# A change to a kernel

A Trainium2 kernel in Tile for eight cores. Each change is traced through the code before it is run; then its result is given, and at the end why.

## The inputs

From the reference program:

~~~python
kernel_name = 'mk_conv_seq_d1_conv_nchw512_be1c3b'
_drawn_inputs = setup_float32
def setup_float32(seed: int = 0):
    np.random.seed(seed)
    _w = jnp.asarray
    def _rec_inputs():
        import jax
        import jax.numpy as jnp
        _gk = jax.random.key(0)
        x = 7.22e-05 + 1 * jax.random.normal(jax.random.fold_in(_gk, 1), (16, 512, 32, 32), jnp.float32)
        return x
    x = _rec_inputs()
    def _L0_conv_setup():
        import jax, jax.numpy as jnp
        import numpy as np
        EPS_W = 0.0001
        EPS_PIX = 1e-08
        B_CONTRIB = 0.3
        def normalize_weight(w, eps=EPS_W):
            O = w.shape[0]
            fan_in = w.size // O
            wf = w.reshape(O, fan_in)
            n = jnp.linalg.norm(wf, axis=1, keepdims=True)
            alpha = np.float32(np.sqrt(1.0 / fan_in, dtype=np.float32))
            return (wf / (eps + alpha * n)).reshape(w.shape)
        def pixnorm(x, eps=EPS_PIX):
            return x / jnp.sqrt(jnp.mean(x * x, axis=-1, keepdims=True) + eps)
        key = jax.random.key(0)
        k1, k2, k3 = jax.random.split(key, 3)
        B, C, H, W = (16, 512, 32, 32)
        x = jax.random.normal(k1, (B, C, H, W), dtype=jnp.float32)
        w_proj = jax.random.normal(k2, (3 * C, C, 1, 1), dtype=jnp.float32)
        w_out = jax.random.normal(k3, (C, C, 1, 1), dtype=jnp.float32)
        return {'x': x, 'w_proj': w_proj, 'w_out': w_out}
    _L0_conv_all = _L0_conv_setup()
    _L0_conv_in = {k: v for k, v in _L0_conv_all.items() if k in ('w_proj', 'w_out', )}
    del _L0_conv_all
    return {
        "x": x,
        "L0_conv_w_proj": _L0_conv_in["w_proj"],
        "L0_conv_w_out": _L0_conv_in["w_out"],
    }
def setup_float32(seed=0):
    import zlib
    import numpy as np
    out = dict(_drawn_inputs(seed))
    spreads = {}
    factors = {}
    for name, (base, spread) in spreads.items():
        noise = np.random.default_rng([zlib.crc32(name.encode()), seed]).standard_normal(out[name].shape)
        drawn = base * np.exp(spread * noise) if base else spread * noise
        out[name] = jnp.asarray(drawn.astype(out[name].dtype))
    for name, factor in factors.items():
        out[name] = (out[name] * factor).astype(out[name].dtype)
    return out
def setup_inputs():
    return {k: jnp.asarray(v).astype(jnp.bfloat16) for k, v in setup_float32(0).items()}
~~~

## The kernel

This version passes the check below.

~~~python
import heapq
import math
from collections import deque
from concourse import mybir, bass
from concourse.libnrt import PhysicalAddress, get_dma_mask_from_physical, logical_to_physical_core_id
from concourse.masks import make_identity
BF = mybir.dt.bfloat16
F32 = mybir.dt.float32
ACT = mybir.ActivationFunctionType
ALU = mybir.AluOpType
ET = mybir.EngineType
AX = mybir.AxisListType
NB, CT, NP, NQ, N = 2, 4, 4, 4, 1024
WIN, NST, NMM = 2, 2, 4
HOR, SLACK, BAL, YU, AU, AS, TU, VU, OU = 9.0, 1600.0, 5000.0, 2.2, 6.0, 0.4, 2.5, 1.6, 2.6
ORDER = [(0, p, q) for p in range(2) for q in range(NQ)]
ORDER += [(0, p, q) for p in range(2, NP) for q in range(2)]
ORDER += [(0, 2, 2), (0, 2, 3), (1, 0, 0), (0, 3, 2), (1, 1, 0), (0, 3, 3), (1, 0, 1), (1, 2, 0), (1, 3, 0)]
ORDER += [(1, p, 1) for p in range(1, NP)] + [(1, p, q) for q in range(2, NQ) for p in range(NP)]
EPS_W, EPS_PIX, B_C = 1e-4, 1e-8, 0.3
SAFE = 160.0
A_C = 1.0 - B_C
DIV = math.sqrt(A_C * A_C + B_C * B_C)
def input_shard_spec():
    return {"x": (("core_a", "core_b", "hbm"), None, None, None)}
def kernel(tc, ins, outs):
    nc = tc.nc
    x, wp, wo, out = ins["x"], ins["L0_conv_w_proj"], ins["L0_conv_w_out"], outs[0]
    PE, V, S, G = nc.tensor, nc.vector, nc.scalar, nc.gpsimd
    xv = x[:, :, :, :].rearrange("b (t p) h w -> b p t (h w)", p=128)
    ov = out[:, :, :, :].rearrange("b (t p) h w -> b t p (h w)", p=128)
    ovr = out[:, :, :, :].rearrange("(r b) c h w -> b r c (h w)", b=NB)
    wpv = wp[:, :, :, :].rearrange("(p e t d) c u v -> e d p t (c u v)", p=NP, e=2, t=3, d=64)
    wov = wo[:, :, :, :].rearrange("(t p) c u v -> p t (c u v)", p=128)
    events = [(0, 0, 4, 0, 512), (0, 0, 4, 512, 512), (1, 0, 4, 0, 256), (1, 0, 4, 256, 256), (1, 0, 4, 512, 256),
              (1, 0, 2, 768, 256), (1, 2, 2, 768, 256)]
    from contextlib import ExitStack
    with ExitStack() as es:
        pool = lambda name, bufs, **k: es.enter_context(tc.tile_pool(name=name, bufs=bufs, **k))
        cp = pool("const", 1)
        dp = pool("dram", 1, space=bass.MemoryType.DRAM)
        wk = pool("work", 3)
        qkp = pool("qk", 8)
        ppool = pool("probs", 4)
        ps_s = pool("ps_s", NST, space=bass.MemoryType.PSUM)
        ps_m = pool("ps_m", NMM, space=bass.MemoryType.PSUM)
        land = [dp.tile([7, nt, 128, nf], BF, name=f"land{i}") for i, (b, t0, nt, f0, nf) in enumerate(events)]
        es.enter_context(tc.manual_schedule(engines={ET.PE, ET.Pool, ET.DVE, ET.Activation, ET.SP}))
        wr = cp.tile([128, NP, 3, 512], BF, name="wr")
        wor = cp.tile([128, CT, 512], BF, name="wor")
        xs = [cp.tile([128, CT, N], BF, name=f"x{b}") for b in range(NB)]
        for e, q in ((0, nc.sync), (1, nc.scalar)):
            q.dma_start(out=wr[e * 64:e * 64 + 64, 0], in_=wpv[e][:, 0])
        for f, q in ((0, nc.sync), (512, nc.scalar)):
            q.dma_start(out=xs[0][:, :, f:f + 512], in_=xv[0][:, :, f:f + 512])
        for p in range(1, NP):
            for e in range(2):
                nc.sync.dma_start(out=wr[e * 64:e * 64 + 64, p], in_=wpv[e][:, p])
        space = [(wr[:].rearrange("p a b c -> p (a b c)"), 0, range(4)), (wor[:].rearrange("p a b -> p (a b)"), 0, range(4, 7))]
        ys = []
        for flat, o, which in space:
            for n in which:
                nt, nf = events[n][2], events[n][4]
                ys.append(flat[:, o:o + nt * nf].rearrange("p (t f) -> p t f", t=nt))
                o += nt * nf
        ident = cp.tile([128, 128], BF, name="ident")
        make_identity(nc, ident[:])
        epsc = cp.tile([128, 1], F32, name="epsc")
        G.memset(epsc[:], EPS_PIX)
        S.preload_act_table_set("natural_log_exp_and_others")
        warm = cp.tile([128, 512], BF, name="warm")
        V.memset(warm[:], 0.0)
        pw = ps_s.tile([128, 2, 2, 256], F32, name="st")
        for i in range(18):
            PE.matmul(pw[:, i % 2].rearrange("p a b -> p (a b)"), warm[:, 0:128], warm[:], start=True, stop=True)
        ev, seq = [], [0]
        free, ready = dict(ACT=0.0, DVE=0.0, POOL=0.0), dict(ACT=[], DVE=[], POOL=[])
        done, mm, nm = {}, [0.0] * NMM, [0]
        def push(t, chain):
            if chain:
                seq[0] += 1
                heapq.heappush(ev, (t, seq[0], chain))
        def drain_events(t):
            while True:
                best = (ev[0][0], "") if ev else (1e30, "")
                for eng, q in ready.items():
                    while q and q[0][3][0] is None:
                        heapq.heappop(q)
                    if q:
                        best = min(best, (max(free[eng], q[0][4]), eng)) if len(q) == 1 else \
                            min(best, (max(free[eng], min(z[4] for z in q)), eng))
                if best[0] > t:
                    return
                if best[1] == "":
                    t0, _, chain = heapq.heappop(ev)
                    opts, mark = chain[0][:2]
                    if isinstance(opts, (int, float)):
                        push(t0 + opts, chain[1:])
                        continue
                    prio = chain[0][2] if len(chain[0]) > 2 else 1
                    box = [chain]
                    for o in opts:
                        seq[0] += 1
                        heapq.heappush(ready[o[0]], (prio, seq[0], o, box, t0))
                    continue
                now, eng = best
                prio, _, (_, dur, emit), box, t0 = heapq.heappop(ready[eng])
                chain, box[0] = box[0], None
                e = free[eng] = max(now, t0) + dur
                emit()
                if chain[0][1] is not None:
                    chain[0][1](e)
                push(e + 60, chain[1:])
        def dn(*name):
            return lambda e: done.__setitem__(name, e + 100)
        def fr(*name):
            k = nm[0] % NMM
            nm[0] += 1
            mm[k] = 1e17
            def mark(e):
                mm[k] = e + 60
                if name:
                    done[name] = e + 100
            return mark
        to_transpose = [3 * (NP - 1) + CT + 2 * NB * NP]
        cc_, waiting = [], []
        def dma_transpose(dst, src, counted=True):
            nc.sync.dma_start_transpose(out=dst, in_=src)
            if counted:
                to_transpose[0] -= 1
        def open_collective():
            cc_.append(es.enter_context(tc.collective(
                replica_groups=[list(range(8))], shared_outs=[l[:] for l in land], sems=len(events))))
        def opened(e):
            cc_.append(None)
            for n in waiting:
                start_send(n, e)
        def start_send(n, e):
            if len(cc_) < 2:
                waiting.append(n)
                return
            print("EVENT", n, e, flush=True)
            push(e + 60, [([("POOL", 500, lambda: send(n))], None), (8500 if n < 2 else 5500, None),
                          ([("POOL", 500, lambda: receive(n))], None)])
        wnorm = cp.tile([128, 16], F32, name="wnorm")
        wscale = cp.tile([128, 16], F32, name="wscale")
        wT = [cp.tile([128, CT, 384], BF, name=f"wT{p}") for p in range(NP)]
        woT = [cp.tile([128, CT, 128], BF, name=f"woT{c}") for c in range(CT)]
        def w_prep(srcs, col, mul, names, t0):
            n, left, ws_ = len(srcs), [len(srcs)], wscale[:, col:col + len(srcs)]
            def square(i, act):
                sq = wk.tile([128, 512], BF, name="wsa" if act else "wsv", bufs=1)
                acc = wnorm[:, col + i:col + i + 1]
                if act:
                    S.activation(sq[:], srcs[i], ACT.Square, accum_out=acc)
                else:
                    V.scalar_tensor_tensor(out=sq[:], in0=srcs[i], scalar=1.0, in1=srcs[i], op0=ALU.mult, op1=ALU.mult,
                                           accum_out=acc)
            def root():
                S.activation(ws_, wnorm[:, col:col + n], ACT.Ln)
                S.activation(ws_, ws_, ACT.Exp, scale=0.5)
            def inv():
                V.tensor_scalar(ws_, ws_, EPS_W * math.sqrt(512.0), 1.0 / mul, op0=ALU.add, op1=ALU.mult)
                V.reciprocal(ws_, ws_)
            def scale(i):
                scaled[names[i]] = wk.tile([128, 512], BF, name="ws", bufs=4)
                V.tensor_scalar(scaled[names[i]][:], srcs[i], wscale[:, col + i:col + i + 1], None, op0=ALU.mult)
            def last(e):
                left[0] -= 1
                if not left[0]:
                    push(e + 60, [([("ACT", 200, root)], None), ([("DVE", 200, inv)], None)] +
                         [([("DVE", 260, lambda i=i: scale(i))], lambda e, i=i: scaled_at(names[i], e)) for i in range(n)])
            for i in range(n):
                push(t0, [([("ACT", 620, lambda i=i: square(i, True)), ("DVE", 600, lambda i=i: square(i, False))], last)])
        scaled = {}
        def scaled_at(name, e):
            if name[:2] == ("w", 0):
                done[("s",) + name] = e + 100
                return
            dst = wT[name[1]][:, :, name[2] * 128:name[2] * 128 + 128] if name[0] == "w" else woT[name[1]][:]
            dma_transpose(dst, scaled[name][:])
            if name == ("w", 1, 2):
                nc.sync.dma_start(out=wor[:], in_=wov)
                nc.sync.dma_start(out=xs[1][:], in_=xv[1])
            done[name] = e + 2600
        def w_transpose(name, dst):
            pt = ps_m.tile([128, CT, 128], BF, name="pt", tag="mm")
            for c in range(CT):
                PE.transpose(pt[:, c, :], scaled[name][:, c * 128:c * 128 + 128], ident[:])
            return [([("DVE", 331, lambda: V.tensor_copy(dst, pt[:])), ("ACT", 500, lambda: S.copy(dst, pt[:]))], fr(*name), 0)]
        safe = [cp.tile([128, 32], BF, name=f"safe{b}") for b in range(NB)]
        for b in range(NB):
            G.memset(safe[b][:], 1.0)
        ones = cp.tile([128, 128], BF, name="ones")
        G.memset(ones[:], 1.0)
        bad = [cp.tile([1, 1], mybir.dt.int32, name=f"bad{b}") for b in range(NB)]
        keep = [cp.tile([128, 1], mybir.dt.uint8, name=f"keep{b}") for b in range(NB)]
        bad_reg = {}
        def flag(b):
            pf = ps_m.tile([128, 32], F32, name="pf", tag="mm")
            PE.matmul(pf[:], ones[:], safe[b][:], start=True, stop=True)
            def low():
                lo = wk.tile([128, 1], F32, name="lo")
                V.tensor_reduce(lo[:], pf[:], axis=AX.X, op=ALU.min)
                V.tensor_scalar(bad[b][:], lo[0:1, :], 127.5, None, op0=ALU.is_lt)
                V.tensor_scalar(keep[b][:], lo[:], 127.5, None, op0=ALU.is_ge)
            return [([("DVE", 200, low)], fr("F", b), 0)]
        def load_flag(b):
            bad_reg[b] = nc.values_load(bad[b][0:1, 0:1], engines=[ET.PE, ET.Activation, ET.DVE, ET.Pool, ET.SP])
            done["FL", b] = 0.0
            return []
        def guard(b):
            with tc.If(bad_reg[b] > 0):
                st = ps_m.tile([128, 512], F32, name="st", tag="mm")
                with tc.For_i(0, 8) as it:
                    for p in range(NP):
                        attention_with_max(b, p, it, st)
            done["G", b] = 0.0
            return [([("DVE", 300, lambda: None)], fr(), 0)]
        def attention_with_max(b, p, it, st):
            qkT, ve = qkv[b, p]["qkT"], qkv[b, p]["ve"]
            of = wk.tile([128, 128], BF, name="of", bufs=1)
            qf = wk.tile([128, 128], BF, name="qf", bufs=1)
            V.tensor_copy(qf[:], qkT[:, bass.ds(it, 1), 0, :].rearrange("c a n -> c (a n)"))
            for e in range(2):
                sl = slice(e * 64, e * 64 + 64)
                def rows(k):
                    PE.matmul(st[:], qf[sl, :], qkT[sl, 4 * k:4 * k + 4, 1, :], start=True, stop=True)
                mx = wk.tile([128, 8], F32, name="mx", bufs=1)
                for k in range(2):
                    rows(k)
                    V.tensor_reduce(mx[:, k:k + 1], st[:], axis=AX.X, op=ALU.max)
                V.tensor_tensor(mx[:, 2:3], mx[:, 0:1], mx[:, 1:2], op=ALU.max)
                V.tensor_scalar(mx[:, 3:4], mx[:, 2:3], -0.125, None, op0=ALU.mult)
                pr = wk.tile([128, 1024], BF, name="pr", bufs=1)
                prT = wk.tile([128, 2, 512], BF, name="prT", bufs=1)
                for k in range(2):
                    rows(k)
                    S.activation(pr[:, k * 512:k * 512 + 512], st[:], ACT.Exp, bias=mx[:, 3:4], scale=0.125,
                                 accum_out=mx[:, 4 + k:5 + k])
                for k in range(2):
                    for j in range(4):
                        PE.matmul(st[:, j * 128:j * 128 + 128], pr[:, k * 512 + j * 128:k * 512 + j * 128 + 128], ident[:],
                                  start=True, stop=True)
                    V.tensor_copy(prT[:, k, :], st[:])
                for j in range(8):
                    PE.matmul(st[:, 0:64], prT[:, j // 4, j % 4 * 128:j % 4 * 128 + 128], ve[:, j, e, 0:64],
                              start=j == 0, stop=j == 7)
                V.tensor_tensor(mx[:, 6:7], mx[:, 4:5], mx[:, 5:6], op=ALU.add)
                V.reciprocal(mx[:, 7:8], mx[:, 6:7])
                V.tensor_scalar(of[:, e * 64:e * 64 + 64], st[:, 0:64], mx[:, 7:8], None, op0=ALU.mult)
            PE.matmul(st[:, 0:128], of[:], ident[:], start=True, stop=True)
            V.tensor_copy(oT[b][:, p, bass.ds(it * 128, 128)], st[:, 0:128])
        qkv = {}
        def qkv_proj(b, p, t):
            if t == 0:
                d = dict(
                    raw=wk.tile([128, 8, 384], BF, name="raw", bufs=4), ve=qkp.tile([128, 8, 2, 65], BF, name="ve"),
                    qkT=qkp.tile([128, 8, 2, 128], BF, name="qkT"), ms=wk.tile([128, 8, 6], F32, name="ms"),
                    r=wk.tile([128, 8, 6], BF, name="r"), qkn=wk.tile([128, 8, 256], BF, name="qkn", bufs=3))
                qkv[b, p] = d
                G.memset(d["ve"][:, :, :, 64:65], 1.0)
            d = qkv[b, p]
            raw, ms, r = d["raw"], d["ms"], d["r"]
            pm = ps_m.tile([128, 384], F32, name="pm", tag="mm")
            for c in range(CT):
                PE.matmul(pm[:], xs[b][:, c, t * 128:t * 128 + 128], wT[p][:, c, :], start=c == 0, stop=c == CT - 1)
            chain = [([("DVE", 465, lambda: V.tensor_copy(raw[:, t, :], pm[:])),
                       ("ACT", 500, lambda: S.copy(raw[:, t, :], pm[:]))], fr(), 0)]
            if t % 2:
                two = raw[:, t - 1:t + 1, :]
                sq = [None]
                def square(act):
                    sq[0] = wk.tile([128, 2, 384], BF, name="sq")
                    if act:
                        S.activation(sq[0][:], two, ACT.Square)
                    else:
                        G.tensor_tensor(sq[0][:], two, two, op=ALU.mult)
                chain.append(([("ACT", 750, lambda: square(True)), ("POOL", 1600, lambda: square(False))], None))
                chain.append(([("DVE", 865, lambda: V.tensor_reduce(
                    ms[:, t - 1:t + 1, :], sq[0][:].rearrange("p t (s d) -> p t s d", d=64), axis=AX.X, op=ALU.add))],
                    dn("R", b, p, t)))
            if t % 4 == 3:
                hs = slice(t - 3, t + 1)
                rw = raw[:, hs, :].rearrange("p t (s d) -> p t s d", d=64)
                def root():
                    ln = wk.tile([128, 4, 6], F32, name="ln")
                    S.activation(ln[:], ms[:, hs, :], ACT.Ln, bias=epsc[:, 0:1], scale=1.0 / 64)
                    S.activation(r[:, hs, :], ln[:], ACT.Exp, scale=-0.5)
                def check():
                    c1 = wk.tile([128, 8, 4], F32, name="c1")
                    c2 = wk.tile([128, 8, 4], BF, name="c2")
                    G.tensor_tensor(c1[:], ms[:, :, 0:4], r[:, :, 0:4], op=ALU.mult)
                    G.tensor_tensor(c1[:], c1[:], r[:, :, 0:4], op=ALU.mult)
                    G.tensor_scalar(c2[:], c1[:], SAFE, None, op0=ALU.is_le)
                    G.tensor_tensor(safe[b][:], safe[b][:], c2[:].rearrange("p t s -> p (t s)"), op=ALU.mult)
                def qk_(eng):
                    eng.tensor_tensor(d["qkn"][:, hs, :].rearrange("p t (s d) -> p t s d", d=64), rw[:, :, 0:4, :],
                                      r[:, hs, 0:4].unsqueeze(3).to_broadcast([128, 4, 4, 64]), op=ALU.mult)
                def v_():
                    G.tensor_tensor(d["ve"][:, hs, :, 0:64], rw[:, :, 4:6, :],
                                    r[:, hs, 4:6].unsqueeze(3).to_broadcast([128, 4, 2, 64]), op=ALU.mult)
                chain.append(([("ACT", 400, root)], None if t < 7 else lambda e: push(e + 60, [([("POOL", 500, check)], dn("C", b, p))])))
                chain.append(([("POOL", 1900, lambda: qk_(G)), ("DVE", 1140, lambda: qk_(V))], lambda e: qk_at(b, p, t // 4, e)))
                chain.append(([("POOL", 1000, v_)], dn("V", b, p, t // 4)))
            return chain
        def qk_at(b, p, h, e):
            d = qkv[b, p]
            dma_transpose(d["qkT"][:, 4 * h:4 * h + 4].rearrange("c t s n -> c (t s) n"),
                          d["qkn"][:, 4 * h:4 * h + 4].rearrange("n t c -> n (t c)"))
            done["T", b, p, h] = e + 3200
            if not to_transpose[0]:
                push(e + 3200, [([("POOL", 500, open_collective)], opened)])
        probs = {}
        def scores(u, jj):
            b, p, q = u
            if jj == 0:
                probs[u] = ppool.tile([128, 4, 2, 2, 256], BF, name="P")
            qkT = qkv[b, p]["qkT"]
            st = ps_s.tile([128, 2, 2, 256], F32, name="st")
            for k in range(2):
                j = 2 * jj + k
                for e in range(2):
                    sl = slice(e * 64, e * 64 + 64)
                    PE.matmul(st[:, e, k, :], qkT[sl, j, 1, :], qkT[sl, 2 * q:2 * q + 2, 0, :],
                              start=True, stop=True)
            return st
        def exps(u, jj, st):
            S.activation(probs[u][:, jj], st[:], ACT.Exp, scale=0.125)
        oall = {}
        oT = [cp.tile([128, NP, N], BF, name=f"oT{b}") for b in range(NB)]
        po_ = {}
        def av(u, j0=0, j1=8):
            b, p, q = u
            P, ve = probs[u], qkv[b, p]["ve"]
            if j0 == 0:
                po_[u] = ps_m.tile([128, 2, 2, 65], F32, name="po", tag="mm"), fr("AV", u)
            po, mark = po_[u]
            for e in range(2):
                for i in range(2):
                    for j in range(j0, j1):
                        PE.matmul(po[:, i, e, :], P[:, j // 2, e, j % 2, i * 128:i * 128 + 128], ve[:, j, e, :],
                                  start=(j == 0 if j1 - j0 == 8 else j == e == i == 0),
                                  stop=(j == 7 if j1 - j0 == 8 else j == 7 and e == i == 1))
            if j1 < 8:
                return []
            def norm():
                oall[u] = wk.tile([128, 2, 2, 64], BF, name="oall", bufs=10)
                rl = wk.tile([128, 2, 2], F32, name="rl")
                V.reciprocal(rl[:], po[:, :, :, 64])
                V.tensor_tensor(oall[u][:], po[:, :, :, 0:64], rl[:].unsqueeze(3).to_broadcast([128, 2, 2, 64]), op=ALU.mult)
            return [([("DVE", 450, norm)], mark, 0)]
        def o_transpose(us):
            pt = ps_m.tile([128, len(us), 256], BF, name="pt", tag="mm")
            for k, u in enumerate(us):
                for i in range(2):
                    PE.transpose(pt[:, k, i * 128:i * 128 + 128], oall[u][:, i].rearrange("p e d -> p (e d)"), ident[:])
            b, p, q = us[0]
            if len(us) == 1:
                dst, src = oT[b][:, p, q * 256:q * 256 + 256], pt[:, 0, :]
            elif us[1][2] == q:
                dst, src = oT[b][:, p:p + 2, q * 256:q * 256 + 256], pt[:]
            else:
                dst, src = oT[b][:, p, q * 256:q * 256 + 512].rearrange("p (a f) -> p a f", a=2), pt[:]
            m = fr()
            def mark(e):
                m(e)
                for u in us:
                    done["OT", u] = e + 100
            if ("G", b) in done:
                return [([("DVE", 70 + 270 * len(us), lambda: V.copy_predicated(
                    dst, keep[b][:].unsqueeze(2).to_broadcast([128, len(us), 256]) if len(us) > 1 else
                    keep[b][:].to_broadcast([128, 256]), src))], mark, 0)]
            return [([("DVE", 70 + 131 * len(us), lambda: V.tensor_copy(dst, src)),
                      ("ACT", 130 + 215 * len(us), lambda: S.copy(dst, src))], mark, 0)]
        pm_ = {}
        pieces = [nt * nf // 512 for _, _, nt, _, nf in events]
        def out_proj(b, q, ch, p0=0, p1=NP):
            if p0 == 0:
                pm_[b, q, ch] = ps_m.tile([128, 2, 256], F32, name="pm", tag="mm"), fr("Y", b, q, ch)
            pm, mark = pm_[b, q, ch]
            for c in range(2):
                for p in range(p0, p1):
                    PE.matmul(pm[:, c, :], woT[2 * ch + c][:, p, :], oT[b][:, p, q * 256:q * 256 + 256], start=p == 0 and (p1 - p0 == NP or c == 0),
                              stop=p == NP - 1 and (p1 - p0 == NP or c == 1))
            if p1 < NP:
                return []
            for n, (eb, t0, nt, f0, nf) in enumerate(events):
                if eb == b and t0 <= 2 * ch < t0 + nt and f0 <= q * 256 < f0 + nf:
                    break
            dst = ys[n][:, 2 * ch - t0:2 * ch - t0 + 2, q * 256 - f0:q * 256 - f0 + 256]
            def res():
                V.scalar_tensor_tensor(out=dst, in0=xs[b][:, 2 * ch:2 * ch + 2, q * 256:q * 256 + 256], scalar=A_C / DIV,
                                       in1=pm[:], op0=ALU.mult, op1=ALU.add)
            chain = [([("DVE", 598, res)], mark, 0)]
            pieces[n] -= 1
            if not pieces[n]:
                m0 = mark
                if n < len(events) - 2:
                    chain[0] = (chain[0][0], lambda e: (m0(e), start_send(n, e)), 0)
                else:
                    chain[0] = (chain[0][0], lambda e: (m0(e), print("EVENT", n, e, flush=True)), 0)
                if n < len(events) - 2:
                    pass
                elif not pieces[-1] and not pieces[-2]:
                    chain.append(([("POOL", 500, last_pieces)], None))
            return chain
        first = [True]
        def store_own(n, q):
            b, t0, nt, f0, nf = events[n]
            q.dma_start(out=ov[b, t0:t0 + nt, :, f0:f0 + nf].rearrange("t p f -> p t f"), in_=ys[n])
        def store_others(n, q, arm):
            b, t0, nt, f0, nf = events[n]
            ld, sem = land[n], cc_[0].sems[n]
            tot = 0
            for rr in range(1, 8):
                ph = logical_to_physical_core_id(arm.logical + rr, 0)
                tot += get_dma_mask_from_physical(ph, arm.pa.phys).bit_count()
            cc_[0].wait_inc(sem, tot, acquire=[ld[:]])
            q.dma_start(out=ovr[b, 1:8, t0 * 128:(t0 + nt) * 128, f0:f0 + nf], in_=ld.rearrange("r t p f -> r (t p) f"))
        def remote(n, arm):
            r = arm.logical % 8
            pa = PhysicalAddress.from_phys(logical_to_physical_core_id(arm.logical - r, 0))
            mask = get_dma_mask_from_physical(arm.pa.phys, pa.phys)
            cc_[0].remote_dma(land[n][r - 1].rearrange("t p f -> p t f"), ys[n], remote_sem=cc_[0].sems[n],
                          pid=pa.pnc, routing_id=pa.rid, dma_engine_mask=mask)
        def send(n):
            for arm in tc.SwitchCoreId([ET.Pool, ET.SP], n=128):
                if arm.logical % 8 == 0:
                    if first[0]:
                        cc_[0].wait_entry_barrier(synchronizes=[land[n][:]])
                    store_own(n, nc.sync)
                else:
                    remote(n, arm)
            first[0] = False
        def receive(n):
            for arm in tc.SwitchCoreId([ET.Pool, ET.SP], n=128):
                if arm.logical % 8 == 0:
                    store_others(n, nc.sync, arm)
        def last_pieces():
            n = len(events) - 2
            for arm in tc.SwitchCoreId([ET.Pool, ET.SP, ET.Activation], n=128):
                if arm.logical % 8 == 0:
                    store_own(n, nc.sync)
                    store_own(n + 1, nc.scalar)
                    store_others(n, nc.sync, arm)
                    store_others(n + 1, nc.scalar, arm)
                else:
                    remote(n, arm)
                    remote(n + 1, arm)
        units = ORDER
        pos = {u: n for n, u in enumerate(units)}
        first_use = {}
        for n, (b, p, q) in enumerate(units):
            first_use.setdefault((b, p), n)
        work = []
        def add(urg, cost, needs, name, emit):
            work.append((urg, len(work), cost, needs, name, emit))
        prior = []
        for (b, p), n in first_use.items():
            if b == p == 0:
                for t in range(3):
                    add(n - 8.0, 264, [("s", "w", p, t)], ("w", p, t),
                        lambda p=p, t=t: w_transpose(("w", p, t), wT[p][:, :, t * 128:t * 128 + 128]))
            for t in range(8):
                free_ = [("T", *prior[-3], h) for h in range(2)] if len(prior) > 2 else []
                free_ += [("V", *prior[-4], 1)] if len(prior) > 3 else []
                add(n - AU + AS * t - 9 * (n == 0), 790, [("w", p, t) for t in range(3)] + free_, ("A", b, p, t),
                    lambda b=b, p=p, t=t: qkv_proj(b, p, t))
            prior.append((b, p))
        end = units[-1]
        for n, u in enumerate(units):
            b, p, q = u
            need = [("V", b, p, 0), ("V", b, p, 1)]
            if u == end:
                add(n + 1.5, 792, [("P3", u)] + need, ("AVA", u), lambda u=u: av(u, 0, 6))
                add(n + 1.6, 264, [("P", u), ("AVA", u)], ("AVB", u), lambda u=u: av(u, 6, 8))
            else:
                add(n + VU, 1056, [("P", u)] + need, ("AV", u), lambda u=u: av(u))
        pairs = [[(0, p, q), (0, p, q + 1)] for p in range(NP) for q in (0, 2)]
        pairs += [[(1, p, q), (1, p + 1, q)] for q in range(NQ) for p in (0, 2)]
        pairs[-1:] = [[u] for u in pairs[-1]]
        for us in pairs:
            add(max(pos[u] for u in us) + OU, 132 * len(us), [("AV", u) for u in us], ("OT", us), lambda us=us: o_transpose(us))
        for b in range(NB):
            first_y = min(max(pos[b, p, q] for p in range(NP)) for q in range(NQ))
            add(first_y - 1, 60, [("C", b, p) for p in range(NP)], ("F", b), lambda b=b: flag(b))
            add(first_y - 0.5, 100, [("F", b)], ("FL", b), lambda b=b: load_flag(b))
            add(first_y + YU - 0.3, 1800, [("FL", b)], ("G", b), lambda b=b: guard(b))
        for b in range(NB):
            for q in range(NQ):
                last = max(pos[b, p, q] for p in range(NP))
                for ch in range(2):
                    w = [("wo", c) for c in range(2 * ch, 2 * ch + 2)]
                    f = lambda *a, b=b, q=q, ch=ch: out_proj(b, q, ch, *a)
                    if (b, q) == (1, NQ - 1) and NMM > 3:
                        add(last + 1.55, 788, [("G", b)] + [("OT", (b, p, q)) for p in range(NP - 1)] + w, ("YA", b, q, ch), lambda f=f: f(0, NP - 1))
                        add(last + 3.2, 263, [("OT", (b, NP - 1, q)), ("YA", b, q, ch)], ("YB", b, q, ch), lambda f=f: f(NP - 1, NP))
                    else:
                        add(last + YU, 1050, [("G", b)] + [("OT", (b, p, q)) for p in range(NP)] + w, ("Y", b, q, ch), f)
        work.sort(key=lambda w: w[:2])
        st_free, ns, backlog, act_end = [0.0] * NST, 0, [0], [0.0]
        tiles = deque((u, jj) for u in units for jj in range(4))
        for p, t0 in enumerate((4100.0, 8000.0, 22000.0, 40000.0)):
            w_prep([wr[:, p, t_, :] for t_ in range(3)], 3 * p, 1.0, [("w", p, t_) for t_ in range(3)], t0)
        w_prep([wor[:, c, :] for c in range(CT)], 12, B_C / DIV, [("wo", c) for c in range(CT)], 55000.0)
        t, kept = 5000.0, [0]
        while work or tiles:
            drain_events(t)
            cur = pos[tiles[0][0]] if tiles else 99
            def start(need):
                return max([done.get(z, 1e18) for z in need], default=0.0)
            def pick(t, cur):
                for i, w in enumerate(work):
                    if w[0] > cur + HOR:
                        break
                    if w[4][0] in ("AV", "AVA") and kept[0] > 9:
                        continue
                    if start(w[3]) <= t and (w[4][0] in ("AVB", "YB", "FL") or mm[nm[0] % NMM] <= t):
                        return i
                return None
            if tiles:
                n, tl = 0, list(tiles)[:WIN]
                for i, (u, jj) in enumerate(tl):
                    b, p, q = u
                    need = [("T", b, p, 0), ("T", b, p, 1)]
                    if jj == 0 and pos[u] >= 4:
                        need.append(("AV", units[pos[u] - 4]))
                    if start(need) <= t and st_free[(ns + i) % NST] <= t + 108:
                        n += 1
                    else:
                        break
                hungry = max(act_end[0] - t, 0) + 904 * backlog[0] < SLACK
                rem = sum(w[2] for w in work) + (263 + 108) * len(tiles)
                want = min(len(tl), WIN if rem > 904 * len(tiles) + BAL else 1)
                if n >= want and (hungry or pick(t, cur) is None):
                    t += 108
                    for i in range(n):
                        u, jj = tiles.popleft()
                        print("MODEL", 4, t, "S", u, jj, flush=True)
                        st = scores(u, jj)
                        t += 263
                        backlog[0] += 1
                        def mark(e, u=u, jj=jj, k=ns % NST):
                            st_free[k] = e + 100
                            backlog[0] -= 1
                            act_end[0] = e
                            if jj >= 2:
                                done["P3" if jj == 2 else "P", u] = e + 150
                        st_free[ns % NST] = 1e17
                        ns += 1
                        push(t + 150, [([("ACT", 904, lambda u=u, jj=jj, st=st: exps(u, jj, st))], mark, 0)])
                    t += 108
                    continue
            best = pick(t, cur)
            if best is None:
                t += 25
                if t > 1e6:
                    raise RuntimeError(f"no work can start: {[w[4] for w in work[:8]]} {tiles}")
                continue
            urg, _, cost, needs, name, emit = work.pop(best)
            kept[0] += {"AV": 1, "AVA": 1, "OT": -len(name[1]) if name[0] == "OT" else 0}.get(name[0], 0)
            print("MODEL", dict(w=4, wo=4, A=4, T=8, AV=32, AVA=24, AVB=8, F=1, FL=0, G=0, OT=2 * (len(name[1]) if name[0] == "OT" else 0), Y=8, YA=6, YB=2)[name[0]], t, name, flush=True)
            if name[0] in ("AVA", "YA"):
                done[name] = t
            t += cost
            push(t + 60, emit())
        drain_events(1e9)
~~~

## The check

Each version is built for the chip and then run in the instruction-level simulator with its race detector on. The run must end, and the outputs must be finite and agree with the reference within bounds. A version can fail by a data race, a semaphore race, a deadlock, NaN or inf, wrong values, a read of memory that it has not written, or a refusal by the build. The simulator fills memory that was never written with NaN and refuses most reads of bytes that still belong to an earlier tile. Tile gives a tile its slot at its first write; tiles of one tag take their slots in the order in which the code first writes them, while other ready work may be reordered; a deadlock over slots is found when the kernel is built. The race detector takes semaphore waits and drains, with what follows from them, as order. Queue order serves between TensorE's matmuls and transposes, except in the row-tile case below; on another engine it does not order a compute instruction's write after an earlier compute instruction's read, whatever the distance. It also counts as data races, when nothing orders them, two engines on one PSUM bank and 32-partition quadrant, reads included; two matmuls from different row tiles of one tiling mode into one bank and quadrant; and two Pool instructions in which different Q7 cores both read or both write the same 16 partitions, the cores being counted from each operand's start partition. A wait on an engine's compute instruction covers its earlier compute instructions. Most reads of SBUF or PSUM bytes last written under another tensor's name are refused, padding included.

## Change 1, to the kernel above

~~~diff
--- before.py
+++ after.py
@@ -11,12 +11,14 @@
 ET = mybir.EngineType
 AX = mybir.AxisListType
 NB, CT, NP, NQ, N = 2, 4, 4, 4, 1024
-WIN, NST, NMM = 2, 2, 4
-HOR, SLACK, BAL, YU, AU, AS, TU, VU, OU = 9.0, 1600.0, 5000.0, 2.2, 6.0, 0.4, 2.5, 1.6, 2.6
-ORDER = [(0, p, q) for p in range(2) for q in range(NQ)]
-ORDER += [(0, p, q) for p in range(2, NP) for q in range(2)]
-ORDER += [(0, 2, 2), (0, 2, 3), (1, 0, 0), (0, 3, 2), (1, 1, 0), (0, 3, 3), (1, 0, 1), (1, 2, 0), (1, 3, 0)]
-ORDER += [(1, p, 1) for p in range(1, NP)] + [(1, p, q) for q in range(2, NQ) for p in range(NP)]
+WIN, NST, NMM = 3, 3, 2
+HOR, SLACK, BAL, YU, AU, AS, TU, VU, OU, AB = 32.586, 10717.965, 4410.028, -2.502, 6.872, 0.010, 0.000, 1.361, -6.200, 1.073
+ORDER = [
+    (0, 0, 0), (0, 0, 1), (1, 0, 0), (0, 1, 2), (0, 2, 0), (0, 1, 1), (0, 1, 0), (0, 2, 1),
+    (0, 3, 1), (0, 0, 3), (0, 3, 0), (0, 2, 2), (0, 3, 2), (1, 2, 1), (0, 1, 3), (0, 3, 3),
+    (0, 0, 2), (0, 2, 3), (1, 1, 1), (1, 3, 0), (1, 0, 1), (1, 2, 0), (1, 0, 2), (1, 3, 1),
+    (1, 1, 0), (1, 2, 2), (1, 3, 2), (1, 1, 3), (1, 1, 2), (1, 0, 3), (1, 2, 3), (1, 3, 3),
+]
 EPS_W, EPS_PIX, B_C = 1e-4, 1e-8, 0.3
 SAFE = 160.0
 A_C = 1.0 - B_C
@@ -75,7 +77,7 @@
             PE.matmul(pw[:, i % 2].rearrange("p a b -> p (a b)"), warm[:, 0:128], warm[:], start=True, stop=True)
         ev, seq = [], [0]
         free, ready = dict(ACT=0.0, DVE=0.0, POOL=0.0), dict(ACT=[], DVE=[], POOL=[])
-        done, mm, nm = {}, [0.0] * NMM, [0]
+        done, mm, nm = {("x", 0): 0.0}, [0.0] * NMM, [0]
         def push(t, chain):
             if chain:
                 seq[0] += 1
@@ -179,9 +181,10 @@
                 return
             dst = wT[name[1]][:, :, name[2] * 128:name[2] * 128 + 128] if name[0] == "w" else woT[name[1]][:]
             dma_transpose(dst, scaled[name][:])
-            if name == ("w", 1, 2):
+            if name == ("w", 2, 2):
                 nc.sync.dma_start(out=wor[:], in_=wov)
                 nc.sync.dma_start(out=xs[1][:], in_=xv[1])
+                done["x", 1] = e + 9000
             done[name] = e + 2600
         def w_transpose(name, dst):
             pt = ps_m.tile([128, CT, 128], BF, name="pt", tag="mm")
@@ -465,7 +468,7 @@
             for t in range(8):
                 free_ = [("T", *prior[-3], h) for h in range(2)] if len(prior) > 2 else []
                 free_ += [("V", *prior[-4], 1)] if len(prior) > 3 else []
-                add(n - AU + AS * t - 9 * (n == 0), 790, [("w", p, t) for t in range(3)] + free_, ("A", b, p, t),
+                add(n - AU - AB * b + AS * t - 9 * (n == 0), 790, [("w", p, t) for t in range(3)] + [("x", b)] + free_, ("A", b, p, t),
                     lambda b=b, p=p, t=t: qkv_proj(b, p, t))
             prior.append((b, p))
         end = units[-1]
@@ -501,9 +504,9 @@
         work.sort(key=lambda w: w[:2])
         st_free, ns, backlog, act_end = [0.0] * NST, 0, [0], [0.0]
         tiles = deque((u, jj) for u in units for jj in range(4))
-        for p, t0 in enumerate((4100.0, 8000.0, 22000.0, 40000.0)):
+        for p, t0 in enumerate((4100.0, 8000.0, 18000.0, 32000.0)):
             w_prep([wr[:, p, t_, :] for t_ in range(3)], 3 * p, 1.0, [("w", p, t_) for t_ in range(3)], t0)
-        w_prep([wor[:, c, :] for c in range(CT)], 12, B_C / DIV, [("wo", c) for c in range(CT)], 55000.0)
+        w_prep([wor[:, c, :] for c in range(CT)], 12, B_C / DIV, [("wo", c) for c in range(CT)], 50000.0)
         t, kept = 5000.0, [0]
         while work or tiles:
             drain_events(t)
~~~

### Trace

1. The diff, hunk by hunk.
 - Constants: `WIN, NST, NMM = 3, 3, 2` alters the PSUM pools `ps_s` (tag st) and `ps_m` (tag mm), the scores window, and the branch `NMM > 3`. The urgencies change and `AB` is new.
 - `ORDER`: a new list of units, which feeds `first_use`, `prior`, `pairs`' positions, `probs` and `oall`.
 - `done = {("x", 0): 0.0}`: model state only.
 - `scaled_at`: the `wor` and `xs[1]` loads move from `("w", 1, 2)` to `("w", 2, 2)`, and `("x", 1)` is set.
 - `add(...)` for `qkv_proj`: it gains the need `("x", b)` and the term `AB * b`.
 - `w_prep` start times: 18000, 32000 and 50000.

2. PSUM space. `st` is [128, 2, 2, 256] F32, which is 4096 bytes or 2 banks, so three make 6 banks. Every `mm` tile fits one 2 KiB bank: `pm` [128, 2, 256] F32 is 2048 bytes, `po` is 1040, and `pt` [128, 4, 128] BF is 1024. Two make 2 banks. 6 + 2 = 8, exactly the eight banks the Trainium skill gives per partition under "PSUM — Partial Sum Buffer". `pw`, with name "st", shares the st slots. It fits.

3. Is `ORDER` complete? Batch 0 has (0,0,0..3), (0,1,2/1/0/3), (0,2,0/1/2/3) and (0,3,1/0/2/3), 16 units. Batch 1 also gives 16, each once. `end` is (1,3,3), and all q = 3 units of batch 1 sit at positions 27, 29, 30 and 31, so events 5 and 6 still finish last. `pieces` for 5 and 6 is 2 * 256 // 512 = 1 each, and one `out_proj` call closes each.

4. Split accumulation with two mm slots. With `NMM` at 2 the YA/YB branch is skipped, and the whole Y runs with `p1 - p0 == NP`, so start is at p == 0 and stop at p == 3. AVA/AVB remains: `av(u, 0, 6)` takes slot k through `fr`, which sets `mm[k] = 1e17`. One more task may use the other slot; the next finds `mm[nm % 2]` closed. Can AVB itself be blocked? The test `w[4][0] in ("AVB", "YB", "FL")` exempts it, and it needs only P and AVA. In that bank only the first matmul has start, and the later groups use disjoint columns, the allowed idiom. It closes.

5. The moved load of `xs[1]`. Could `qkv_proj(1, 0, t)` be emitted before the DMA that writes `xs[1]`? (1,0) is now second in `first_use` with urgency 2 - 6.872 - 1.073 = -5.945, early. The need `("x", b)` is looked up as `done.get(z, 1e18)`, and `done["x", 1]` is set in the statement after `nc.sync.dma_start(out=xs[1][:], in_=xv[1])`. So every matmul on `xs[1]` is traced after its writer and Tile places the wait. `res()` reads `xs[1]` later still. `wor` is loaded near 20500 in model time and squared from 50000.

6. `ys` over `wr` and `wor`. Event areas are 2048 + 2048 + 1024 + 1024 = 6144 = 4 * 3 * 512 in `wr`, and 1024 + 512 + 512 = 2048 in `wor`. The first write there needs OT for all four p, so every `wr` read is already traced. Batch 1, q = 2 writes come long after the `wo` scales. Writer and reader keep the same tile.

7. Weight chain. Could `scale` of p = 1 hold DVE while a p = 0 transpose needs an mm copy behind it? The `ws` tag has 4 slots. p = 0 starts at 4100: squares end near 5400, scales near 6900, and three transposes with two mm slots finish near 7800. p = 1's scales come after 8000 + 1500. The copies precede them in the trace.

8. Order of A tasks and their slots. `prior` is (0,0), (1,0), (0,1), (0,2), (0,3), (1,2), (1,1), (1,3). (1,0) waits for `("x", 1)` near 29500, so (0,1) and (0,2) run first; (0,2) needs T of (0,0). Likely emission is (0,0), (0,1), (0,2), (1,0), (1,1), (0,3), (1,2), (1,3). With three `qkn` slots, the fourth user (1,0) reuses (0,0)'s slot, whose T was a need of (0,2). The eighth, (1,3), needs T of (0,3). With four `raw` slots, the fifth user reuses (0,0)'s, whose `v_` is long emitted. `qkT` and `ve` have 8 slots for 8 owners. No owner is found whose last access is traced behind a waiting successor.

9. Collective opening. `to_transpose` is 9 + 4 + 16 = 29, and only `qk_at` tests `if not to_transpose[0]`. If a `wo` transpose were the 29th, `open_collective` would never be pushed and `cc_[0]` would fail. `wo` starts at 50000 and its root has an earlier `seq` than (1,3)'s. (1,3) needs T of (0,3), which follows (1,0) and w3 (near 37000), so (0,3) ends near 49000 and (1,3)'s last `qk_at` falls past 60000. The estimate keeps `qk_at` last, with several microseconds of margin.

10. `oall`, 10 slots. Pairs are now far apart: (1,0,0) at 2 waits for (1,1,0) at 24. Counting AVs without a partner: after (1,2,1) at 13, the open ones are (1,0,0), (0,1,2), (0,0,3), (0,2,2), (0,3,2) and (1,2,1), six. Then (0,1,3), (0,3,3), (0,0,2) and (0,2,3) close four. `kept[0] > 9` therefore never stops all progress. A strictly rotating slot choice would tie the thirteenth `oall` to (1,0,0)'s transpose. Slots come from a free pool, so any freed slot serves; the allocator's code is not printed.

11. The early guard. G(0) has urgency 8 - 2.802 = 5.198 but needs FL, F and all C. It could be traced before a last `v_`. The later write is then ordered after the read, and the branch runs only when `bad > 0`. `ms * r * r` is about 64, below `SAFE` = 160, so it is not taken. OT traced before G is overwritten by the guard where bad; OT after G uses `keep`. Values hold either way.

12. Scores with three tiles: `st_free[k]` is 1e17 until `exps` is emitted, and `need` holds `("AV", units[pos - 4])` for the four `probs` slots. Each slot's last reader is therefore traced first.

13. Weighing. No certain fault appears; the changes mostly reorder traced work whose waits Tile draws. The riskiest new access is the early read of `xs[1]`, closed by the need `("x", b)` with `done["x", 1]` set after the DMA. What remains is a slot deadlock through `oall`, or a collective left unopened. The forecast is a pass.

Verdict before the run: it passes the check (chance of passing: 75 in 100).

### Result

The version passed the check.

## Why change 1 passed

A near version read memory that it had not written, or went out of bounds:

~~~text
concourse.bass_interp.WorkerFailure: Worker process crashed during simulation: 1 (exit code 1), 2 (exit code 1), 3 (exit code 1), 4 (exit code 1), 5 (exit code 1), 6 (exit code 1), 7 (exit code 1), 8 (exit code 1)
Worker 1 raised RuntimeError: Attempt to read data for sbuf tensor x1_126 (id: 9) accessed memory that's uninitialized
(The other workers' errors are in this exception's `raised`, and on stderr.)
~~~

From that version to this one:

~~~diff
--- before.py
+++ after.py
@@ -78,5 +78,5 @@
         ev, seq = [], [0]
         free, ready = dict(ACT=0.0, DVE=0.0, POOL=0.0), dict(ACT=[], DVE=[], POOL=[])
-        done, mm, nm = {}, [0.0] * NMM, [0]
+        done, mm, nm = {("x", 0): 0.0}, [0.0] * NMM, [0]
         def push(t, chain):
             if chain:
@@ -185,4 +185,5 @@
                 nc.sync.dma_start(out=wor[:], in_=wov)
                 nc.sync.dma_start(out=xs[1][:], in_=xv[1])
+                done["x", 1] = e + 9000
             done[name] = e + 2600
         def w_transpose(name, dst):
@@ -468,5 +469,5 @@
                 free_ = [("T", *prior[-3], h) for h in range(2)] if len(prior) > 2 else []
                 free_ += [("V", *prior[-4], 1)] if len(prior) > 3 else []
-                add(n - AU - AB * b + AS * t - 9 * (n == 0), 790, [("w", p, t) for t in range(3)] + free_, ("A", b, p, t),
+                add(n - AU - AB * b + AS * t - 9 * (n == 0), 790, [("w", p, t) for t in range(3)] + [("x", b)] + free_, ("A", b, p, t),
                     lambda b=b, p=p, t=t: qkv_proj(b, p, t))
             prior.append((b, p))
~~~

The place most likely to break is the first read of `xs[1]`. `ORDER` puts (1, 0, 0) at position 2. Its projection, `("A", 1, 0, t)`, has urgency 2 - 6.872 - 1.073 = -5.945 at t = 0 and uses only the p = 0 weights. As second entry in `first_use` it gets no `free_` need. The load of `xs[1]` now follows `("w", 2, 2)`, whose preparation starts at 18000.

Tile draws a read's wait from writers already traced, so the code must trace the load first. `[("x", b)]` does this: `done.get(z, 1e18)` holds the task until `done["x", 1] = e + 9000`, set directly after `nc.sync.dma_start(out=xs[1][:], in_=xv[1])`. The seed `("x", 0): 0.0` keeps batch 0 free.

The near version lacks exactly those three pieces, and its message names `x1_126` as uninitialized. The `xs[1]` tile is named `x1`; the reader was likely a `qkv_proj` matmul, though the message does not name the instruction.

The kernel before needed no such entry: there (1, 0) came fifth, needed T of (0, 1), and so waited for `("w", 1, 2)`, whose branch issued the load. The deciding rule comes from the code and the message.

On a chip. No chip run of this version is shown, and a pass in the simulator leaves that open.

The trace in hindsight. The forecast was right. Step 5 decided it: it found the early urgency of (1, 0), asked whether the read could be traced before its writer, and closed the question with the need and the `done` entry. Steps 7, 8 and 9 rest on estimated model times, and step 10 on the unprinted slot allocator. The pass settles their doubts for this version: no slot deadlock occurred and the collective opened. Step 8 covers `qkn`, `raw`, `qkT` and `ve`, but omits the three-slot `ms` and `r`; `v_` is the last reader of `r`. Step 11's case with the guard taken is not run, since its own figure of about 64 stays below `SAFE`. Its "Values hold either way" is too broad for that case: if the guard were taken with a last `v_` traced after it, `attention_with_max` would read that part of `ve` before it is written.

To carry over. When a change reorders units or delays an input load in a kernel whose Python code orders the trace, check that each consumer's needs include the event after which the load is traced. An ordering that formerly followed from another need may be gone.
